# A change to a kernel

A Trainium2 kernel in Tile for eight cores. Each change is traced through the code before it is run; then its result is given, and at the end why.

## The inputs

From the reference program:

~~~python
kernel_name = 'mk_adj_ffn_d1_adj_256_592363'
~~~

The reference program's inputs, by name, type and shape, before any split over the cores:

~~~text
x: bfloat16 [2708, 256]
adj: bfloat16 [2708, 2708]
L0_gnn_gat_W: bfloat16 [3, 256, 256]
L0_gnn_gat_a: bfloat16 [3, 512, 1]
L0_gnn_edge_Wih: bfloat16 [768, 256]
L0_gnn_edge_Whh: bfloat16 [768, 256]
L0_gnn_edge_bih: bfloat16 [768]
L0_gnn_edge_bhh: bfloat16 [768]
L0_gnn_node_Wih: bfloat16 [768, 256]
L0_gnn_node_Whh: bfloat16 [768, 256]
L0_gnn_node_bih: bfloat16 [768]
L0_gnn_node_bhh: bfloat16 [768]
L0_ffn_Wr: bfloat16 [256, 8]
L0_ffn_br: bfloat16 [8]
L0_ffn_W1: bfloat16 [8, 256, 512]
L0_ffn_b1: bfloat16 [8, 512]
L0_ffn_W2: bfloat16 [8, 512, 256]
L0_ffn_b2: bfloat16 [8, 256]
L0_ffn_gamma: bfloat16 [256]
L0_ffn_beta: bfloat16 [256]
~~~

## The kernel

This version passes the check below. Lines that stand in the diff are not repeated here, as marked.

~~~python
import ml_dtypes
import numpy as np
import concourse.bass as bass
from concourse import mybir
from concourse.alu_op_type import AluOpType as OP
from concourse.masks import make_identity
from concourse.mybir import ActivationFunctionType as AF
N, H, NH, F, E = 2708, 256, 3, 512, 8
R = 340
NB = 22
RT = [(0, 128), (128, 128), (256, 84)]
BIG = 1e30
GROUP = [list(range(8))]
f32, bf = mybir.dt.float32, mybir.dt.bfloat16
UNITS = [(t, i, 128, [(i, 128 * t, 0, 128)]) for t in range(2) for i in range(NH)]
UNITS += [(2, 3, 126, [(0, 256, 0, 84), (1, 256, 84, 42)]), (3, 4, 126, [(1, 298, 0, 42), (2, 256, 42, 84)])]
def cb(b):
    return 128 * b if b < 21 else N - 128
def input_shard_spec():
    return {}
def _consts():
# ... lines 22 to 36 stand in the diff
    x, adj, out = ins["x"], ins["adj"], outs[0]
    AXX = mybir.AxisListType.X
    pid = nc.partition_id()
    last = pid // 7
    def within(e, lo, hi):
        return nc.s_assert_within(e, lo, hi, skip_runtime_bounds_check_because="pid is below 8")
    start = [within(pid * R + 128 * t - last * 12, 0, N - RT[t][1]) for t in range(3)]
# ... lines 44 to 50 stand in the diff
        tc.sbuf_pool(name="tmp", bufs=2) as tmp,
        tc.psum_pool(name="ps", bufs=4) as ps,
        tc.psum_pool(name="pg", bufs=2) as pg,
        tc.psum_pool(name="pa", bufs=1) as pa,
    ):
# ... lines 56 to 85 stand in the diff
        def rsqrt(dst, src, p, k):
            G.tensor_scalar(out=dst, in0=src, scalar1=1e-5, scalar2=None, op0=OP.add)
            G.tensor_tensor(out=dst, in0=dst, in1=nhalf[0:p, 0:k], op=OP.pow)
        def layer_stats(src, mvs, rs, k):
# ... lines 90 to 225 stand in the diff
        Y.dma_start(out=Wrb[:], in_=ins["L0_ffn_Wr"][:, :].rearrange("(h p) e -> p h e", p=128))
        brb = w.tile([128, E], bf, name="brb")
        Y.dma_start(out=brb[:], in_=ins["L0_ffn_br"][:].partition_broadcast(128))
        gbb = w.tile([128, 2, H], bf, name="gbb")
        Y.dma_start(out=gbb[:, 0], in_=ins["L0_ffn_gamma"][:].partition_broadcast(128))
        Y.dma_start(out=gbb[:, 1], in_=ins["L0_ffn_beta"][:].partition_broadcast(128))
        rm_d = np.zeros((8, 128, 3), ml_dtypes.bfloat16)
        for r in range(8):
            for t, (o, n) in enumerate(RT):
                for p in range(n):
                    rm_d[r, p, t] = 0.0 if (r == 7 and o + p < 12) else 1.0
        rmt = nc.inline_tensor(rm_d, name="rowmask")
        rmf = w.tile([128, 3], bf, name="rmf")
# ... lines 239 to 245 stand in the diff
        x2 = w.tile([128, 3, H], f32, name="x2")
        G.memset(x2[:, 2], 0.0)
        def neighbour_sum():
            for b_ in range(2):
                nsp = pa.tile([128, 512], f32, name=f"nsp{b_}", tag=["rz", "nn"][b_])
                for b in range(NB):
                    T.matmul(nsp[:, 0:R], lhsT=hb[:, b, 128 * b_ : 128 * b_ + 128], rhs=A_T[:, b], start=(b == 0), stop=(b == NB - 1))
                S.copy(nsT[:, b_], nsp[:, 0:R])
        def gru_prep():
            layer_stats(X6[:, 3:6], mv[:, 3:6], rstd[:, 3:6], 3)
            for t in range(3, 6):
                V.tensor_scalar(out=hh[:, t], in0=X6[:, t], scalar1=mv[:, t, 0:1], scalar2=rstd[:, t : t + 1], op0=OP.subtract, op1=OP.mult)
            tp = bank("tph", bf)
            for b_ in range(2):
                for t in range(3):
                    T.transpose(tp[:, 128 * (3 * b_ + t) : 128 * (3 * b_ + t) + 128], hh[:, 3 + t, 128 * b_ : 128 * b_ + 128], ident[:])
            S.copy(hT[:].rearrange("p a t c -> p (a t c)"), tp[:, 0:768])
            for k in range(4):
                for b_ in range(2):
                    tp = bank("tpg", bf)
                    for q in range(6):
                        T.transpose(tp[:, 128 * q : 128 * q + 128], gru[:, k, q, 128 * b_ : 128 * b_ + 128], ident[:])
                    S.copy(gT[:, k, b_], tp[:, 0:768])
        def gru_cell(k, t, inT, base, dst):
            o, n = RT[t]
            rz = pa.tile([128, 512], f32, name="rz", tag="rz")
            nn = pa.tile([128, 512], f32, name="nn", tag="nn")
            T.matmul(rz[0:n], lhsT=ones[0:2, 0:n], rhs=brow[:, k, 0], start=True, stop=False)
            T.matmul(nn[0:n], lhsT=ones[0:2, 0:n], rhs=brow[:, k, 1], start=True, stop=False)
            for b_ in range(2):
                T.matmul(rz[0:n], lhsT=hT[:, b_, t, 0:n], rhs=gT[:, 2 * k + 1, b_, 0:512], start=False, stop=False)
                T.matmul(nn[0:n, 256:512], lhsT=hT[:, b_, t, 0:n], rhs=gT[:, 2 * k + 1, b_, 512:768], start=False, stop=False)
            for b_ in range(2):
                T.matmul(rz[0:n], lhsT=inT(b_), rhs=gT[:, 2 * k, b_, 0:512], start=False, stop=(b_ == 1))
                T.matmul(nn[0:n, 0:256], lhsT=inT(b_), rhs=gT[:, 2 * k, b_, 512:768], start=False, stop=(b_ == 1))
            th = tmp.tile([128, 512], bf, name="th")
            S.activation(out=th[0:n], in_=rz[0:n], func=AF.Tanh, scale=0.5)
            u = tmp.tile([128, H], f32, name="u")
            V.scalar_tensor_tensor(out=u[0:n], in0=th[0:n, 0:256], scalar=1.0, in1=nn[0:n, 256:512], op0=OP.add, op1=OP.mult)
            V.scalar_tensor_tensor(out=u[0:n], in0=u[0:n], scalar=0.5, in1=nn[0:n, 0:256], op0=OP.mult, op1=OP.add)
            nt = tmp.tile([128, H], bf, name="nt")
            S.activation(out=nt[0:n], in_=u[0:n], func=AF.Tanh)
            zg = tmp.tile([128, H], bf, name="zg")
            V.tensor_scalar(out=zg[0:n], in0=th[0:n, 256:512], scalar1=0.5, scalar2=0.5, op0=OP.mult, op1=OP.add)
            dd = tmp.tile([128, H], bf, name="dd")
            V.tensor_tensor(out=dd[0:n], in0=hh[0:n, 3 + t], in1=nt[0:n], op=OP.subtract)
            V.tensor_tensor(out=dd[0:n], in0=dd[0:n], in1=zg[0:n], op=OP.mult)
            V.tensor_tensor(out=dd[0:n], in0=dd[0:n], in1=nt[0:n], op=OP.add)
            V.scalar_tensor_tensor(out=dst[0:n, t], in0=dd[0:n], scalar=dcol[0:n, t : t + 1], in1=base, op0=OP.mult, op1=OP.add)
        def edge_gru(t):
            o, n = RT[t]
            gru_cell(0, t, lambda b_: nsT[:, b_, o : o + n], X6[0:n, 3 + t], xe)
        mv2 = w.tile([128, 3, 2], f32, name="mv2")
        rs2 = w.tile([128, 3], f32, name="rs2")
        tf = xe
        tb = w.tile([128, 3, H], bf, name="tb")
        tT = w.tile([128, 2, 3, 128], bf, name="tT")
        rmb = w.tile([128, 3, 128], bf, name="rmb")
        G.tensor_copy(rmb[:], rmf[:].unsqueeze(2).broadcast_to([128, 3, 128]))
        def second_norm(t):
            layer_stats(x2[:, t : t + 1], mv2[:, t : t + 1], rs2[:, t : t + 1], 1)
            V.tensor_scalar(out=tb[:, t], in0=x2[:, t], scalar1=mv2[:, t, 0:1], scalar2=rs2[:, t : t + 1], op0=OP.subtract, op1=OP.mult)
            V.tensor_scalar(out=tf[:, t], in0=x2[:, t], scalar1=mv2[:, t, 0:1], scalar2=rs2[:, t : t + 1], op0=OP.subtract, op1=OP.mult)
            tp = bank("tpt", bf)
            for b_ in range(2):
                T.transpose(tp[:, 128 * b_ : 128 * b_ + 128], tb[:, t, 128 * b_ : 128 * b_ + 128], ident[:])
            S.copy(tT[:, :, t], tp[:, 0:256].rearrange("p (a c) -> p a c", a=2))
        GT = w.tile([128, NH, 2, R], bf, name="GT")
        esT = w.tile([128, 2, R], bf, name="esT")
# ... lines 315 to 353 stand in the diff
            gn = tmp.tile([128, H], bf, name="gn")
            S.activation(out=gn[0:n], in_=gp[0:n], func=AF.Copy, scale=iden[0:n, u : u + 1])
            gt = bank("gt", bf)
            for b_ in range(2):
                T.transpose(gt[:, 128 * b_ : 128 * b_ + n], gn[0:n, 128 * b_ : 128 * b_ + 128], ident[0:n, 0:n])
            gt3 = gt[:, 0:256].rearrange("p (a c) -> p a c", a=2)
            for i, r0, p0, m in parts:
                S.copy(GT[:, i, :, r0 : r0 + m], gt3[:, :, p0 : p0 + m])
        def node(t):
            o, n = RT[t]
            ep = bank("ep")
            ep3 = ep[:, 0:256].rearrange("p (a c) -> p a c", a=2)
            for a_ in range(2):
                for i in range(NH):
                    for b_ in range(2):
                        T.matmul(ep3[:, a_, 0:n], lhsT=gw[:, i, b_, 128 * a_ : 128 * a_ + 128], rhs=GT[:, i, b_, o : o + n], start=(i + b_ == 0), stop=(i + b_ == 3))
            S.mul(esT[:, :, o : o + n], ep3[:, :, 0:n], 1.0 / NH)
# ... lines 371 to 400 stand in the diff
        for e in range(E):
            Y.dma_start(out=W1[:, e], in_=ins["L0_ffn_W1"][e].rearrange("(h p) f -> p h f", p=128))
        for e in range(E):
            Y.dma_start(out=W2[:, e], in_=ins["L0_ffn_W2"][e].rearrange("(q p) d -> p q d", p=128))
        tpb = bank("tpb", bf)
        T.transpose(tpb[:, 0:32], b1q[:], ident[0:32, 0:32])
        b1T = w.tile([128, E, 4], f32, name="b1T")
# ... lines 408 to 414 stand in the diff
        for b_ in range(2):
            for t in range(3):
                T.matmul(csp[:, 128 * b_ : 128 * b_ + 128], lhsT=tb[:, t, 128 * b_ : 128 * b_ + 128], rhs=rmb[:, t], start=(t == 0), stop=(t == 2))
        csb = ov.tile([128, 2, 128], f32, name="csb", offset=46336)
        V.tensor_copy(csb[:].rearrange("p a c -> p (a c)"), csp[:, 0:256])
        lgp = bank("lgp")
        for b_ in range(2):
            T.matmul(lgp[:, 0:E], lhsT=csb[:, b_], rhs=Wr[:, b_], start=(b_ == 0), stop=(b_ == 1))
        lgs = w.tile([128, E], f32, name="lgs")
        V.tensor_copy(lgs[:], lgp[:, 0:E])
        lga = w.tile([128, 8, E], f32, name="lga")
        gather(lga[:], lgs[:], "R p f -> S p R f")
        tTf = tT[:].rearrange("p a t c -> p a (t c)")
        rt = w.tile([128, 16, 8], f32, name="rt")
        V.tensor_reduce(out=rt[:, 0], in_=lga[:].rearrange("p s e -> p e s"), axis=AXX, op=OP.add)
        V.scalar_tensor_tensor(out=rt[:, 1], in0=rt[:, 0], scalar=1.0 / N, in1=brb[:], op0=OP.mult, op1=OP.add)
        def softmax8(dst, src, c):
            V.tensor_reduce(out=rt[:, 10, c : c + 1], in_=src, axis=AXX, op=OP.max, negate=True)
            S.activation(out=dst, in_=src, func=AF.Exp, bias=rt[:, 10, c : c + 1], accum_out=rt[:, 11, c : c + 1])
            V.reciprocal(rt[:, 12, c : c + 1], rt[:, 11, c : c + 1])
            V.tensor_scalar(out=dst, in0=dst, scalar1=rt[:, 12, c : c + 1], scalar2=None, op0=OP.mult)
        softmax8(rt[:, 2], rt[:, 1], 0)
        cap = float(np.ceil(N * 1.25 / E))
        V.tensor_scalar(out=rt[:, 3], in0=rt[:, 2], scalar1=float(N), scalar2=cap, op0=OP.mult, op1=OP.max)
        V.reciprocal(rt[:, 4], rt[:, 3])
        V.scalar_tensor_tensor(out=rt[:, 5], in0=rt[:, 4], scalar=cap, in1=rt[:, 2], op0=OP.mult, op1=OP.mult)
        softmax8(rt[:, 6], rt[:, 5], 1)
        S.activation(out=warm[:], in_=rt[:, 6, 0:1], func=AF.Gelu)
        V.max(rt[:, 7], rt[:, 6])
        ix = w.tile([128, 8], mybir.dt.uint32, name="ix")
        V.max_index(ix[:], rt[:, 7], rt[:, 6])
        wt = w.tile([128, 4], f32, name="wt")
        V.tensor_tensor(out=wt[:, 0:1], in0=rt[:, 7, 0:1], in1=rt[:, 7, 1:2], op=OP.subtract)
        S.activation(out=wt[:, 1:2], in_=wt[:, 0:1], func=AF.Tanh, scale=0.5)
        V.tensor_scalar(out=wt[:, 2:3], in0=wt[:, 1:2], scalar1=0.5, scalar2=0.5, op0=OP.mult, op1=OP.add)
        V.tensor_scalar(out=wt[:, 3:4], in0=wt[:, 1:2], scalar1=-0.5, scalar2=0.5, op0=OP.mult, op1=OP.add)
        W1s = late[:, 0:2048].rearrange("p (k h f) -> p k h f", k=2, h=2)
        W2s = late[:, 2048:4096].rearrange("p (k q d) -> p k q d", k=2, q=4)
        b1s = w.tile([128, 2, 4], f32, name="b1s")
        b2s = w.tile([1, 2, H], bf, name="b2s")
        for k in range(2):
            ev = V.value_load(ix[0:1, k : k + 1], min_val=0, max_val=E - 1)
            V.tensor_copy(W1s[:, k].unsqueeze(1), W1[:, bass.ds(ev, 1)])
            V.tensor_copy(b1s[:, k].unsqueeze(1), b1T[:, bass.ds(ev, 1)])
            V.tensor_scalar(out=W2s[:, k].unsqueeze(1), in0=W2[:, bass.ds(ev, 1)], scalar1=wt[:, 2 + k : 3 + k], scalar2=None, op0=OP.mult)
            V.tensor_scalar(out=b2s[:, k].unsqueeze(1), in0=b2r[:, bass.ds(ev, 1)], scalar1=wt[0:1, 2 + k : 3 + k], scalar2=None, op0=OP.mult)
        yps = [pa.tile([128, 512], f32, name="yp0", tag="rz"), pa.tile([128, 512], f32, name="yp1", tag="nn")]
        yp = [yps[0][:, 0:256], yps[1][:, 0:256], pg.tile([128, H], f32, name="yp2", tag="g")[:]]
        hid = ov.tile([128, 2, 4, 384], bf, name="hid", offset=47360)
        for t, (o, n) in enumerate(RT):
            for k in range(2):
                T.matmul(yp[t][0:n], lhsT=ones[0:1, 0:n], rhs=b2s[:, k], start=(k == 0), stop=False)
        for k in range(2):
            for q in range(4):
                hp = bank("hp")
                for b_ in range(2):
                    T.matmul(hp[:, 0:R], lhsT=W1s[:, k, b_, 128 * q : 128 * q + 128], rhs=tTf[:, b_, 0:R], start=(b_ == 0), stop=(b_ == 1))
                S.activation(out=hid[:, k, q, 0:R], in_=hp[:, 0:R], func=AF.Gelu, bias=b1s[:, k, q : q + 1])
                for t, (o, n) in enumerate(RT):
                    T.matmul(yp[t][0:n], lhsT=hid[:, k, q, o : o + n], rhs=W2s[:, k, q], start=False, stop=(k == 1 and q == 3))
        fin = ov.tile([128, 3, H], bf, name="fin", offset=53504)
        G.memset(fin[:, 2], 0.0)
        yt = ov.tile([128, 3, H], f32, name="yt", offset=55040)
        mv3 = w.tile([128, 3, 2], f32, name="mv3")
        rs3 = w.tile([128, 3], f32, name="rs3")
        for t, (o, n) in enumerate(RT):
            G.tensor_tensor(out=x2[0:n, t], in0=x2[0:n, t], in1=gbb[0:n, 1], op=OP.add)
        oall = w.tile([128, 8, 3, H], bf, name="oall", tag="hall")
        for t, (o, n) in enumerate(RT):
            V.tensor_tensor(out=yt[0:n, t], in0=yp[t][0:n], in1=tf[0:n, t], op=OP.add)
            st6 = tmp.tile([128, 6], f32, name="stn")
            V.bn_stats(out=st6[0:n], in_=yt[0:n, t])
            V.bn_aggr(out=mv3[0:n, t], in_=st6[0:n])
            rsqrt(rs3[0:n, t : t + 1], mv3[0:n, t, 1:2], n, 1)
            V.tensor_scalar(out=yt[0:n, t], in0=yt[0:n, t], scalar1=mv3[0:n, t, 0:1], scalar2=rs3[0:n, t : t + 1], op0=OP.subtract, op1=OP.mult)
            V.tensor_tensor(out=yt[0:n, t], in0=yt[0:n, t], in1=gbb[0:n, 0], op=OP.mult)
            V.tensor_tensor(out=fin[0:n, t], in0=yt[0:n, t], in1=x2[0:n, t], op=OP.add)
        gather(oall[:].rearrange("p s t k -> p s (t k)"), fin[:].rearrange("p t k -> p (t k)"), "R p f -> S p R f")
        body = out[0 : 7 * R, :].rearrange("(s r) d -> r s d", r=R)
        for t, (o, n) in enumerate(RT):
            Y.dma_start(out=body[o : o + n], in_=oall[0:n, 0:7, t])
            skip = 12 if t == 0 else 0
            base = N - R + o
            S.dma_start(out=out[base + skip : base + n, :], in_=oall[skip:n, 7, t])
~~~

## The check

Each version is built for the chip and then run in the instruction-level simulator with its race detector on. The run must end, and the outputs must be finite and agree with the reference within bounds. A version can fail by a data race, a semaphore race, a deadlock, NaN or inf, wrong values, a read of memory that it has not written, or a refusal by the build. The simulator fills memory that was never written with NaN and refuses most reads of bytes that still belong to an earlier tile. Tile gives a tile its slot at its first write; tiles of one tag take their slots in the order in which the code first writes them, while other ready work may be reordered; a deadlock over slots is found when the kernel is built.

## Change 1, to the kernel above

~~~diff
--- before.py
+++ after.py
@@ -22,15 +22,23 @@
     c = np.zeros((128, 5 * 128 + 168), np.float32)
     for u in UNITS:
         for i, r0, p0, n in u[3]:
-            for row in (i, 3 + i):
-                c[row, 128 * u[1] + p0 : 128 * u[1] + p0 + n] = -1.0
+            for row in (i, 6 + i):
+                c[row, 128 * u[1] + p0 : 128 * u[1] + p0 + n] = 1.0
     for k, u in enumerate(UNITS[6:]):
         pat = c[:, 640 + 84 * k : 724 + 84 * k]
         pat[:] = 1.0
         for i, r0, p0, n in u[3]:
             for j in range(n):
                 pat[p0 + j, r0 - 256 + j] = 0.0
-    return c.astype(ml_dtypes.bfloat16)
+    d = np.zeros((128, 128 + 7), np.float32)
+    d[:, 0:128] = np.eye(128)
+    for g in range(4):
+        for i in range(3):
+            for l in range(2):
+                d[32 * g + 3 * l + i, 128 + i] = -1.0
+                d[32 * g + 6 + 3 * l + i, 128 + 3 + i] = -1.0
+        d[32 * g + 12, 128 + 6] = 1.0
+    return c.astype(ml_dtypes.bfloat16), d
 def kernel(tc, ins, outs):
     nc = tc.nc
     V, S, G, T, Y = nc.vector, nc.scalar, nc.gpsimd, nc.tensor, nc.sync
@@ -44,7 +52,7 @@
     start42 = within(pid * R + 298 - last * 12, 0, N - 42)
     lnst = [within(pid * 384 + 128 * t - last * (2688 + 128 * t - 2580), 0, N - 128) for t in range(3)]
     shift = within(12 - last * 12, 0, 12)
-    cblob_d = nc.inline_tensor(_consts(), name="cblob")
+    cblob_d, cblobf_d = (nc.inline_tensor(c, name=f"cblob{k}") for k, c in enumerate(_consts()))
     with (
         tc.sbuf_pool(name="w", bufs=1) as w,
         tc.sbuf_pool(name="ov", bufs=1) as ov,
@@ -56,30 +64,38 @@
         def bank(name, dt=f32):
             return ps.tile([128, 512 if dt == f32 else 1024], dt, name=name, tag="sc")
         X6 = w.tile([128, 6, H], bf, name="X6")
-        G.memset(X6[:, 5, :], 0.0)
         gw = w.tile([128, NH, 2, H], bf, name="gw")
-        Y.dma_start(out=gw[:], in_=ins["L0_gnn_gat_W"][:, :, :].rearrange("i (h p) g -> p i h g", p=128))
+        S.dma_start(out=gw[:], in_=ins["L0_gnn_gat_W"][:, :, :].rearrange("i (h p) g -> p i h g", p=128))
         aq = w.tile([12, 128], bf, name="aq")
-        Y.dma_start(out=aq[:], in_=ins["L0_gnn_gat_a"][:, :, :].rearrange("i (q p) o -> (i q) (p o)", p=128))
+        S.dma_start(out=aq[:], in_=ins["L0_gnn_gat_a"][:, :, :].rearrange("i (q p) o -> (i q) (p o)", p=128))
         for t in range(3):
-            S.dma_start(out=X6[:, t, :], in_=x[bass.ds(lnst[t], 128), :])
-        A_r = [w.tile([128, N], bf, name=f"A_r{t}") for t in range(4)]
+            Y.dma_start(out=X6[:, t, :], in_=x[bass.ds(lnst[t], 128), :])
+        A_r = [w.tile([128, N], bf, name=f"A_r{t}") for t in range(3)]
         for t, (o, n) in enumerate(RT):
             Y.dma_start(out=A_r[t][0:n, :], in_=adj[bass.ds(start[t], n), :])
         cbl = w.tile([128, 808], bf, name="cbl")
+        cblf = w.tile([128, 135], f32, name="cblf")
+        Y.dma_start(out=cblf[:], in_=cblobf_d[:, :])
         Y.dma_start(out=cbl[:], in_=cblob_d[:, :])
-        for t, (o, n) in enumerate(RT):
-            Y.dma_start(out=X6[0:n, 3 + t, :], in_=x[bass.ds(start[t], n), :])
+        identf, comb = cblf[:, 0:128], cblf[:, 128:135]
         ident = w.tile([128, 128], bf, name="ident")
         make_identity(nc, ident[:])
-        noti = w.tile([128, 128], bf, name="noti")
-        V.tensor_scalar(out=noti[:], in0=ident[:], scalar1=-1.0, scalar2=1.0, op0=OP.mult, op1=OP.add)
         ones = w.tile([128, 128], bf, name="ones")
         G.memset(ones[:], 1.0)
         nhalf = w.tile([128, 4], f32, name="nhalf")
         G.memset(nhalf[:], -0.5)
+        noti = w.tile([128, 128], bf, name="noti")
+        V.tensor_scalar(out=noti[:], in0=ident[:], scalar1=-1.0, scalar2=1.0, op0=OP.mult, op1=OP.add)
         warm = w.tile([128, 1], f32, name="warm")
         S.activation(out=warm[:], in_=ones[:, 0:1], func=AF.Exp)
+        esend = w.tile([12, 176 + 12 + R], f32, name="esend")
+        vown = w.tile([128, 3, 26], bf, name="vown")
+        dcol = w.tile([128, 3], f32, name="dcol")
+        G.memset(vown[:, :, 12:13], 0.0)
+        G.memset(vown[:, :, 25:26], 1.0)
+        G.memset(dcol[:], 0.0)
+        G.memset(esend[:], 0.0)
+        G.memset(X6[:, 5, :], 0.0)
         mv = w.tile([128, 6, 2], f32, name="mv")
         rstd = w.tile([128, 6], f32, name="rstd")
         hh = w.tile([128, 6, H], bf, name="hh")
@@ -90,136 +106,174 @@
             st6 = tmp.tile([128, k, 6], f32, name=f"st{k}")
             for t in range(k):
                 V.bn_stats(out=st6[:, t], in_=src[:, t])
+            for t in range(k):
                 V.bn_aggr(out=mvs[:, t], in_=st6[:, t])
             rsqrt(rs, mvs[:, :, 1], 128, k)
-        layer_stats(X6[:, 0:3], mv[:, 0:3], rstd[:, 0:3], 3)
-        aqp = bank("aqp", bf)
-        T.transpose(aqp[:, 0:12], aq[:], ident[0:12, 0:12])
-        aT = w.tile([128, 12], bf, name="aT")
-        V.tensor_copy(aT[:], aqp[:, 0:12])
-        WT = ov.tile([128, NH, 2, 2, 128], bf, name="WT", offset=42240)
-        wt_flat = WT[:].rearrange("p i a b c -> p (i a b c)")
-        tpw = [bank(f"tpw{k}", bf) for k in range(2)]
-        k = 0
-        for i in range(NH):
-            for a_ in range(2):
-                for b_ in range(2):
-                    T.transpose(tpw[k // 8][:, 128 * (k % 8) : 128 * (k % 8) + 128], gw[:, i, b_, 128 * a_ : 128 * a_ + 128], ident[:])
-                    k += 1
-        S.copy(wt_flat[:, 0:1024], tpw[0][:])
-        V.tensor_copy(wt_flat[:, 1024:1536], tpw[1][:, 0:512])
-        xtp = bank("xtp", bf)
-        for t in range(3):
-            for b_ in range(2):
-                T.transpose(xtp[:, 128 * (2 * t + b_) : 128 * (2 * t + b_) + 128], X6[:, t, 128 * b_ : 128 * b_ + 128], ident[:])
-        xT = w.tile([128, 6, 128], bf, name="xT")
-        V.tensor_copy(xT[:], xtp[:, 0:768].rearrange("p (k c) -> p k c", k=6))
-        wap = bank("wap")
-        for b_ in range(2):
-            for i in range(NH):
-                for a_ in range(2):
-                    T.matmul(wap[:, 6 * b_ + i : 6 * b_ + i + 4 : 3], lhsT=WT[:, i, a_, b_], rhs=aT[:, 4 * i + a_ : 4 * i + a_ + 3 : 2], start=(a_ == 0), stop=(a_ == 1))
-        wahl = w.tile([128, 2, 12], bf, name="wahl")
-        wap3 = wap[:, 0:12].rearrange("p (b k) -> p b k", b=2)
-        V.tensor_copy(wahl[:, :, 0:6], wap3)
-        V.tensor_tensor(out=wahl[:, :, 6:12], in0=wap3, in1=wahl[:, :, 0:6], op=OP.subtract)
-        vp = bank("vp")
-        for t in range(3):
-            for b_ in range(2):
-                T.matmul(vp[:, 12 * t : 12 * t + 12], lhsT=xT[:, 2 * t + b_], rhs=wahl[:, b_], start=(b_ == 0), stop=(b_ == 1))
-        for b_ in range(2):
-            T.matmul(vp[:, 36:48], lhsT=ones[:], rhs=wahl[:, b_], start=(b_ == 0), stop=(b_ == 1))
-        vp4 = vp[:, 0:48].rearrange("p (t h k) -> p t h k", t=4, h=2)
-        vhi = w.tile([128, 4, 6], f32, name="vhi")
-        V.tensor_copy(vhi[:], vp4[:, :, 0])
-        vs4 = w.tile([128, 4, 6], f32, name="vs4")
-        V.tensor_tensor(out=vs4[:], in0=vp4[:, :, 1], in1=vhi[:], op=OP.add)
-        vf = w.tile([128, 3, 6], f32, name="vf")
-        V.tensor_tensor(out=vf[:], in0=mv[:, 0:3, 0:1].broadcast_to([128, 3, 6]), in1=vs4[:, 3:4].broadcast_to([128, 3, 6]), op=OP.mult)
-        V.tensor_tensor(out=vf[:], in0=vs4[:, 0:3], in1=vf[:], op=OP.subtract)
-        V.tensor_tensor(out=vf[:], in0=vf[:], in1=rstd[:, 0:3].unsqueeze(2).broadcast_to([128, 3, 6]), op=OP.mult)
-        vown = w.tile([128, 3, 26], bf, name="vown")
-        G.memset(vown[:, :, 12:13], 0.0)
-        G.memset(vown[:, :, 25:26], 1.0)
-        vfp = vf[:].rearrange("p t (s i) -> p t s i", s=2)
-        vo = vown[:, :, 0:12].rearrange("p t (s l i) -> p t s l i", s=2, l=2)
-        V.tensor_copy(vo[:, :, :, 0], vfp)
-        V.tensor_tensor(out=vo[:, :, :, 1], in0=vfp, in1=vo[:, :, :, 0], op=OP.subtract)
-        S.copy(vown[:, :, 13:19], vown[:, :, 6:12])
-        V.tensor_copy(vown[:, :, 19:25], vown[:, :, 0:6])
-        for t in range(3):
+        def norm_rows(t):
             V.tensor_scalar(out=hh[:, t], in0=X6[:, t], scalar1=mv[:, t, 0:1], scalar2=rstd[:, t : t + 1], op0=OP.subtract, op1=OP.mult)
-        vall = w.tile([128, 8, 3, 26], bf, name="vall")
-        hall = w.tile([128, 8, 3, H], bf, name="hall", tag="hall")
         def gather(dst, src, pat):
             with tc.collective(replica_groups=GROUP, shared_outs=[dst], sems=1) as cc:
                 inc = cc.remote_dma_broadcast_einops(dst, src, remote_sem=cc.sems[0], repeat=pat)
                 cc.wait_inc(cc.sems[0], 16, acquire=[dst])
-        gather(vall[:].rearrange("p s t k -> p s (t k)"), vown[:].rearrange("p t k -> p (t k)"), "R p f -> S p R f")
-        gather(hall[:].rearrange("p s t k -> p s (t k)"), hh[:, 0:3].rearrange("p t k -> p (t k)"), "R p f -> S p R f")
-        vb = vall[:].rearrange("p s t k -> p (s t) k")
-        hb = hall[:].rearrange("p s t k -> p (s t) k")
-        dcol = w.tile([128, 3], f32, name="dcol")
-        G.memset(dcol[:], 0.0)
-        dj = tmp.tile([128, 128], bf, name="dj")
         A_T = w.tile([128, NB, R], bf, name="A_T")
         P_T = ov.tile([128, NB, R], bf, name="P_T", offset=0)
         M_T = ov.tile([128, NB, R], bf, name="M_T", offset=14976)
         dup = 128 - (N - 21 * 128)
-        zp = pg.tile([128, 3, 13], f32, name="zp", tag="g")
-        V.memset(zp[:], 0.0)
-        for t, (o, n) in enumerate(RT):
+        CH = ((0, 8), (8, 8), (16, 6))
+        dj = w.tile([128, 128], bf, name="dj")
+        def adj_diag(t):
+            o, n = RT[t]
             dia = A_r[t][0:n, bass.ds(start[t], n)]
             V.tensor_tensor_reduce(out=dj[0:n, 0:n], in0=dia, in1=ident[0:n, 0:n], scale=1.0, scalar=0.0, op0=OP.mult, op1=OP.add, accum_out=dcol[0:n, t : t + 1])
             V.tensor_tensor(out=dia, in0=dia, in1=noti[0:n, 0:n], op=OP.mult)
-            for b0, nb in ((0, 8), (8, 8), (16, 6)):
-                tp = bank("tpa", bf)
-                tp3 = tp[:].rearrange("p (b c) -> p b c", b=8)
-                for b in range(b0, b0 + nb):
-                    T.transpose(tp3[:, b - b0, 0:n], A_r[t][0:n, cb(b) : cb(b) + 128], ident[0:n, 0:n])
-                S.copy(A_T[:, b0 : b0 + nb, o : o + n], tp3[:, 0:nb, 0:n])
-                V.tensor_scalar(out=P_T[:, b0 : b0 + nb, o : o + n], in0=tp3[:, 0:nb, 0:n], scalar1=0.0, scalar2=None, op0=OP.is_gt)
-                if b0 == 16:
-                    G.memset(A_T[0:dup, 21, o : o + n], 0.0)
-                    G.memset(P_T[0:dup, 21, o : o + n], 0.0)
-                V.tensor_scalar(out=M_T[:, b0 : b0 + nb, o : o + n], in0=A_T[:, b0 : b0 + nb, o : o + n], scalar1=0.0, scalar2=None, op0=OP.is_lt)
-        for t, (o, n) in enumerate(RT):
-            for b in range(NB):
-                T.matmul(zp[0:n, t], lhsT=P_T[:, b, o : o + n], rhs=vb[:, b, 0:13], start=(b == 0), stop=False)
-            for b in range(NB):
-                T.matmul(zp[0:n, t], lhsT=M_T[:, b, o : o + n], rhs=vb[:, b, 13:26], start=False, stop=(b == NB - 1))
-        zs = w.tile([128, 3, 2, 2, 3], f32, name="zs")
-        V.tensor_copy(zs[:].rearrange("p t s l i -> p t (s l i)"), zp[:, :, 0:12])
-        ef = w.tile([128, 3, 2, 3], f32, name="ef")
-        V.tensor_tensor(out=ef[:], in0=zs[:, :, :, 0], in1=zs[:, :, :, 1], op=OP.add)
-        V.scalar_tensor_tensor(out=ef[:], in0=ef[:], scalar=0.2, in1=ef[:], op0=OP.mult, op1=OP.max)
-        ehl = w.tile([128, 3, 2, 2, 3], bf, name="ehl")
-        V.tensor_copy(ehl[:, :, :, 0], ef[:])
-        V.tensor_tensor(out=ehl[:, :, :, 1], in0=ef[:], in1=ehl[:, :, :, 0], op=OP.subtract)
-        etp = bank("etp", bf)
-        for t in range(3):
-            T.transpose(etp[0:12, 128 * t : 128 * t + 128], ehl[:, t].rearrange("p s l i -> p (s l i)"), ident[:])
-        esend = w.tile([12, 12 + R], bf, name="esend")
-        G.memset(esend[:], 0.0)
-        V.tensor_copy(esend[:, bass.ds(shift, R)], etp[0:12, 0:R])
-        L = w.tile([12, 8, R], bf, name="L")
-        gather(L[:], esend[:, 12 : 12 + R], "R p f -> S p R f")
-        Lf = L[:].rearrange("p s c -> p (s c)")
+        def adj_T(t, c):
+            o, n = RT[t]
+            b0, nb = CH[c]
+            tp = bank("tpa", bf)
+            tp3 = tp[:].rearrange("p (b c) -> p b c", b=8)
+            for b in range(b0, b0 + nb):
+                T.transpose(tp3[:, b - b0, 0:n], A_r[t][0:n, cb(b) : cb(b) + 128], ident[0:n, 0:n])
+            dst = A_T[:, b0 : b0 + nb, o : o + n]
+            (V.tensor_copy if c == 2 else S.copy)(dst, tp3[:, 0:nb, 0:n])
+            if c == 2:
+                V.memset(A_T[0:dup, 21, o : o + n], 0.0)
+        def adj_masks(t, c, m_eng):
+            o, n = RT[t]
+            b0, nb = CH[c]
+            src = A_T[:, b0 : b0 + nb, o : o + n]
+            V.tensor_scalar(out=P_T[:, b0 : b0 + nb, o : o + n], in0=src, scalar1=0.0, scalar2=None, op0=OP.is_gt)
+            m_eng.tensor_scalar(out=M_T[:, b0 : b0 + nb, o : o + n], in0=src, scalar1=0.0, scalar2=None, op0=OP.is_lt)
+        zp = pg.tile([128, 512], f32, name="zp", tag="g")
+        def logits(cols, blocks=range(NB)):
+            for m, Z_T in enumerate((P_T, M_T)):
+                for b in blocks:
+                    j = b % 4
+                    T.matmul(zp[32 * j : 32 * j + 13, cols], lhsT=vb[:, b, 13 * m : 13 * m + 13], rhs=Z_T[:, b, cols], start=(m == 0 and b < 4), stop=(m == 1 and b + 4 >= NB), tile_position=(0, 32 * j))
+        vall = w.tile([128, 8, 3, 26], bf, name="vall")
+        hall = w.tile([128, 8, 3, H], bf, name="hall", tag="hall")
+        vb = vall[:].rearrange("p s t k -> p (s t) k")
+        hb = hall[:].rearrange("p s t k -> p (s t) k")
+        L = w.tile([12, 8, 182 + R], f32, name="L")
+        ENG = mybir.EngineType
+        with tc.manual_schedule(engines={ENG.PE, ENG.Activation, ENG.DVE}):
+            layer_stats(X6[:, 0:3], mv[:, 0:3], rstd[:, 0:3], 3)
+            aqp = bank("aqp", bf)
+            T.transpose(aqp[:, 0:12], aq[:], ident[0:12, 0:12])
+            WT = ov.tile([128, NH, 2, 2, 128], bf, name="WT", offset=42240)
+            wt_flat = WT[:].rearrange("p i a b c -> p (i a b c)")
+            tpw = [bank(f"tpw{k}", bf) for k in range(2)]
+            k = 0
+            for i in range(NH):
+                for a_ in range(2):
+                    for b_ in range(2):
+                        T.transpose(tpw[k // 6][:, 128 * (k % 6) : 128 * (k % 6) + 128], gw[:, i, b_, 128 * a_ : 128 * a_ + 128], ident[:])
+                        k += 1
+            aT = w.tile([128, 12], bf, name="aT")
+            V.tensor_copy(aT[:], aqp[:, 0:12])
+            S.copy(wt_flat[:, 0:768], tpw[0][:, 0:768])
+            V.tensor_copy(wt_flat[:, 768:1536], tpw[1][:, 0:768])
+            xtp = bank("xtp", bf)
+            for t in range(3):
+                for b_ in range(2):
+                    T.transpose(xtp[:, 128 * (2 * t + b_) : 128 * (2 * t + b_) + 128], X6[:, t, 128 * b_ : 128 * b_ + 128], ident[:])
+            xT = w.tile([128, 6, 128], bf, name="xT")
+            V.tensor_copy(xT[:], xtp[:, 0:768].rearrange("p (k c) -> p k c", k=6))
+            wap = bank("wap")
+            for b_ in range(2):
+                for i in range(NH):
+                    for a_ in range(2):
+                        T.matmul(wap[:, 6 * b_ + i : 6 * b_ + i + 4 : 3], lhsT=WT[:, i, a_, b_], rhs=aT[:, 4 * i + a_ : 4 * i + a_ + 3 : 2], start=(a_ == 0), stop=(a_ == 1))
+            wahl = w.tile([128, 2, 12], bf, name="wahl")
+            wap3 = wap[:, 0:12].rearrange("p (b k) -> p b k", b=2)
+            V.tensor_copy(wahl[:, :, 0:6], wap3)
+            V.tensor_tensor(out=wahl[:, :, 6:12], in0=wap3, in1=wahl[:, :, 0:6], op=OP.subtract)
+            adj_diag(0)
+            vp = bank("vp")
+            for t in range(3):
+                for b_ in range(2):
+                    T.matmul(vp[:, 12 * t : 12 * t + 12], lhsT=xT[:, 2 * t + b_], rhs=wahl[:, b_], start=(b_ == 0), stop=(b_ == 1))
+            for b_ in range(2):
+                T.matmul(vp[:, 36:48], lhsT=ones[:], rhs=wahl[:, b_], start=(b_ == 0), stop=(b_ == 1))
+            vp4 = vp[:, 0:48].rearrange("p (t h k) -> p t h k", t=4, h=2)
+            vhi = w.tile([128, 4, 6], f32, name="vhi")
+            V.tensor_copy(vhi[:], vp4[:, :, 0])
+            vs4 = w.tile([128, 4, 6], f32, name="vs4")
+            V.tensor_tensor(out=vs4[:], in0=vp4[:, :, 1], in1=vhi[:], op=OP.add)
+            vf = w.tile([128, 3, 6], f32, name="vf")
+            V.tensor_tensor(out=vf[:], in0=mv[:, 0:3, 0:1].broadcast_to([128, 3, 6]), in1=vs4[:, 3:4].broadcast_to([128, 3, 6]), op=OP.mult)
+            V.tensor_tensor(out=vf[:], in0=vs4[:, 0:3], in1=vf[:], op=OP.subtract)
+            V.tensor_tensor(out=vf[:], in0=vf[:], in1=rstd[:, 0:3].unsqueeze(2).broadcast_to([128, 3, 6]), op=OP.mult)
+            vfp = vf[:].rearrange("p t (s i) -> p t s i", s=2)
+            vo = vown[:, :, 0:12].rearrange("p t (s l i) -> p t s l i", s=2, l=2)
+            V.tensor_copy(vo[:, :, :, 0], vfp)
+            V.tensor_tensor(out=vo[:, :, :, 1], in0=vfp, in1=vo[:, :, :, 0], op=OP.subtract)
+            S.copy(vown[:, :, 13:19], vown[:, :, 6:12])
+            V.tensor_copy(vown[:, :, 19:25], vown[:, :, 0:6])
+            gather(vall[:].rearrange("p s t k -> p s (t k)"), vown[:].rearrange("p t k -> p (t k)"), "R p f -> S p R f")
+            for c in range(3):
+                adj_T(0, c)
+            adj_masks(0, 0, G)
+            adj_masks(0, 1, G)
+            adj_masks(0, 2, V)
+            for t in range(3):
+                norm_rows(t)
+            gather(hall[:].rearrange("p s t k -> p s (t k)"), hh[:, 0:3].rearrange("p t k -> p (t k)"), "R p f -> S p R f")
+            adj_diag(1)
+            for c in range(3):
+                adj_T(1, c)
+                adj_masks(1, c, V)
+            V.memset(zp[:], 0.0)
+            logits(slice(0, 256))
+            adj_diag(2)
+            for c in range(3):
+                adj_T(2, c)
+                adj_masks(2, c, V)
+            logits(slice(256, R))
+            zs = w.tile([128, R], f32, name="zs")
+            V.tensor_copy(zs[:], zp[:, 0:R])
+            ez = bank("ez")
+            ez3 = ez[:, 0:21].rearrange("p (t k) -> p t k", t=3)
+            V.memset(ez[:, 14:21], 0.0)
+            for t, (o, n) in enumerate(RT):
+                T.matmul(ez3[0:n, t], lhsT=zs[:, o : o + n], rhs=comb, start=True, stop=True)
+            nef = w.tile([128, 3, 6], f32, name="nef")
+            z6 = w.tile([128, 3, 6], f32, name="z6")
+            V.tensor_copy(z6[:], ez3[:, :, 0:6])
+            V.scalar_tensor_tensor(out=nef[:], in0=z6[:], scalar=0.2, in1=z6[:], op0=OP.mult, op1=OP.min)
+            ehl = w.tile([128, 3, 2, 6], bf, name="ehl")
+            V.tensor_copy(ehl[:, :, 0], nef[:])
+            V.tensor_tensor(out=ehl[:, :, 1], in0=nef[:], in1=ehl[:, :, 0], op=OP.subtract)
+            etp, etf = bank("etp", bf), bank("etf")
+            for t in range(3):
+                T.transpose(etf[0:6, 128 * t : 128 * t + 128], nef[:, t], identf)
+            for t in range(3):
+                T.transpose(etp[0:12, 128 * t : 128 * t + 128], ehl[:, t].rearrange("p l i -> p (l i)"), ident[:])
+            esf, esb = esend[0:6, 176:], esend[:, 0:176].bitcast(bf)
+            V.tensor_copy(esf[:, bass.ds(shift, R)], etf[0:6, 0:R])
+            V.tensor_copy(esb[:, bass.ds(shift, R)], etp[0:12, 0:R])
+            gather(L[:], esend[:, 6:], "R p f -> S p R f")
+        Lf = L[0:6, :, 182:]
         gru = ov.tile([128, 4, 6, H], bf, name="gru", offset=29952)
         V.tensor_copy(gru[0:12, :, 0, 0:1], L[:, 0:4, 0:1])
+        ebs = [ov.tile([128, 8 * R], f32, name=f"eb{k}", offset=46336 + 10880 * k) for k in range(2)]
+        Ld = tc.dram_tile([6, 8 * R], f32, name="Ld")
+        Y.dma_start(out=Ld[:, :].rearrange("i (s c) -> i s c", s=8), in_=Lf)
+        def e_load(s, dst):
+            for i, r0, p0, m in next(u for u in UNITS if u[1] == s)[3]:
+                Y.dma_start(out=dst[p0 : p0 + m], in_=Ld[i, :].partition_broadcast(m))
+        for t, (o, n) in enumerate(RT):
+            Y.dma_start(out=X6[0:n, 3 + t, :], in_=x[bass.ds(start[t], n), :])
         for k, (g_, wn) in enumerate([("edge", "Wih"), ("edge", "Whh"), ("node", "Wih"), ("node", "Whh")]):
             Y.dma_start(out=gru[:, k], in_=ins[f"L0_gnn_{g_}_{wn}"][:, :].rearrange("(q p) f -> p q f", p=128))
         brow = w.tile([2, 2, 2, 512], bf, name="brow")
-        G.memset(brow[:], 0.0)
+        for k in range(2):
+            G.memset(brow[:, k, 1], 0.0)
         for k, g_ in enumerate(["edge", "node"]):
             bih, bhh = ins[f"L0_gnn_{g_}_bih"], ins[f"L0_gnn_{g_}_bhh"]
             for j, b_ in enumerate((bih, bhh)):
                 Y.dma_start(out=brow[j : j + 1, k, 0, :], in_=b_[0:512].unsqueeze(0))
                 Y.dma_start(out=brow[j : j + 1, k, 1, 256 * j : 256 * j + 256], in_=b_[512:768].unsqueeze(0))
-        V.tensor_copy(A_r[3][0:12, 0:1], L[:, 0, 0:1])
         Y.dma_start(out=A_r[2][84:126, :], in_=adj[bass.ds(start[2], 42), :])
-        Y.dma_start(out=A_r[3][0:42, :], in_=adj[bass.ds(start42, 42), :])
-        Y.dma_start(out=A_r[3][42:126, :], in_=adj[bass.ds(start[2], 84), :])
         b1q = w.tile([32, 128], bf, name="b1q")
         Y.dma_start(out=b1q[:], in_=ins["L0_ffn_b1"][:, :].rearrange("e (q p) -> (e q) p", p=128))
         Wrb = w.tile([128, 2, E], bf, name="Wrb")
@@ -239,7 +293,7 @@
         Y.dma_start(out=rmf[:], in_=rmt[bass.ds(pid, 1), :, :].squeeze(0))
         for t in range(2):
             V.tensor_scalar(out=A_r[t][:], in0=A_r[t][:], scalar1=0.0, scalar2=BIG, op0=OP.is_le, op1=OP.mult)
-        gT = ov.tile([128, 4, 2, 768], bf, name="gT", offset=68032)
+        gT = ov.tile([128, 4, 2, 768], bf, name="gT", offset=68096)
         hT = w.tile([128, 2, 3, 128], bf, name="hT")
         nsT = w.tile([128, 2, R], bf, name="nsT")
         xe = w.tile([128, 3, H], f32, name="xe")
@@ -315,39 +369,42 @@
         den = w.tile([128, 8], f32, name="den")
         iden = w.tile([128, 8], f32, name="iden")
         mcol = w.tile([128, 8], f32, name="mcol")
-        ebs = [ov.tile([128, N], f32, name=f"eb{k}", offset=46336 + 10848 * k) for k in range(2)]
         def e_broadcast(s, dst):
-            n = 128 if s < 3 else 126
-            for k, c0 in enumerate(range(0, N, 512)):
-                cn = min(512, N - c0)
+            for k in range(8):
                 eb = bank("eb")
-                T.matmul(eb[0:n, 0:cn], lhsT=cbl[0:12, 128 * s : 128 * s + n], rhs=Lf[:, c0 : c0 + cn], start=True, stop=True)
-                if s == 0 and k % 2:
-                    V.tensor_copy(dst[0:n, c0 : c0 + cn], eb[0:n, 0:cn])
-                else:
-                    S.copy(dst[0:n, c0 : c0 + cn], eb[0:n, 0:cn])
+                T.matmul(eb[:, 0:R], lhsT=cbl[0:12, 128 * s : 128 * s + 128], rhs=L[:, k, 0 : R // 2].bitcast(bf), start=True, stop=True)
+                (V.tensor_copy if k % 2 and s == 0 else S.copy)(dst[:, R * k : R * k + R], eb[:, 0:R])
         scs = [ov.tile([128, N], f32, name=f"sc{k}", offset=10848 * k) for k in range(2)]
-        def unit(u, eb, k):
+        Bts = [ov.tile([128, NB, 128], bf, name="Bt0", offset=21696), w.tile([128, NB, 128], bf, name="Bt1")]
+        ecs = [ov.tile([128, 6, 128], bf, name=f"ec{k}", offset=[27328, 42240][k]) for k in range(2)]
+        def ttr(u, eb, k):
             at, s, n, parts = UNITS[u]
-            sc = scs[k % 2]
-            V.tensor_tensor_reduce(out=sc[0:n], in0=eb[0:n], in1=A_r[at][0:n], scale=1.0, scalar=BIG / 10, op0=OP.add, op1=OP.min, accum_out=mcol[0:n, u : u + 1])
+            V.tensor_tensor_reduce(out=scs[k % 2][0:n], in0=eb[0:n, 0:N], in1=A_r[at][0:n], scale=1.0, scalar=BIG / 10, op0=OP.add, op1=OP.min, accum_out=mcol[0:n, u : u + 1])
+        def exps(u, k):
+            n = UNITS[u][2]
             Et = tmp.tile([128, N], bf, name="Et")
-            S.activation(out=Et[0:n], in_=sc[0:n], func=AF.Exp, scale=-1.0, bias=mcol[0:n, u : u + 1], accum_out=den[0:n, u : u + 1])
-            V.tensor_scalar(out=iden[0:n, u : u + 1], in0=den[0:n, u : u + 1], scalar1=1e-30, scalar2=None, op0=OP.max)
-            V.reciprocal(iden[0:n, u : u + 1], iden[0:n, u : u + 1])
-            Bt = tmp.tile([128, NB, 128], bf, name="Bt")
-            for c, (b0, nb) in enumerate(((0, 8), (8, 8), (16, 6))):
+            S.activation(out=Et[0:n], in_=scs[k % 2][0:n], func=AF.Exp, scale=-1.0, bias=mcol[0:n, u : u + 1], accum_out=den[0:n, u : u + 1])
+            return Et
+        def weigh(u, Et, k):
+            at, s, n, parts = UNITS[u]
+            Bt = Bts[k % 2]
+            for c, (b0, nb) in enumerate(CH):
                 tp = bank("tpe", bf)
                 tp3 = tp[:].rearrange("p (b c) -> p b c", b=8)
                 for b in range(b0, b0 + nb):
                     T.transpose(tp3[:, b - b0, 0:n], Et[0:n, cb(b) : cb(b) + 128], ident[0:n, 0:n])
                 src = tp3
                 if c == 2:
-                    ec = tmp.tile([128, 8, 128], bf, name="ec")
+                    ec = ecs[k % 2]
                     S.copy(ec[:, 0:nb, 0:n], tp3[:, 0:nb, 0:n])
                     src = ec
                 for i, r0, p0, m in parts:
                     (G if c == 2 else V).tensor_tensor(out=Bt[:, b0 : b0 + nb, p0 : p0 + m], in0=src[:, 0:nb, p0 : p0 + m], in1=A_T[:, b0 : b0 + nb, r0 : r0 + m], op=OP.mult)
+            V.tensor_scalar(out=iden[0:n, u : u + 1], in0=den[0:n, u : u + 1], scalar1=1e-30, scalar2=None, op0=OP.max)
+            V.reciprocal(iden[0:n, u : u + 1], iden[0:n, u : u + 1])
+            return Bt
+        def aggregate(u, Bt):
+            at, s, n, parts = UNITS[u]
             gp = pg.tile([128, H], f32, name="gp", tag="g")
             for b in range(NB):
                 T.matmul(gp[0:n], lhsT=Bt[:, b, 0:n], rhs=hb[:, b], start=(b == 0), stop=(b == NB - 1))
@@ -371,30 +428,41 @@
             gru_cell(1, t, lambda b_: esT[:, b_, o : o + n], xe[0:n, t], x2)
             second_norm(t)
         e_broadcast(0, ebs[0])
-        e_broadcast(1, ebs[1])
-        unit(0, ebs[0], 0)
-        neighbour_sum()
-        unit(1, ebs[1], 1)
-        e_broadcast(2, ebs[0])
-        gru_prep()
-        unit(2, ebs[0], 2)
-        edge_gru(0)
-        node(0)
-        unit(5, ebs[0], 3)
-        unit(4, ebs[1], 4)
-        e_broadcast(0, ebs[1])
-        edge_gru(1)
-        unit(3, ebs[1], 5)
-        e_broadcast(3, ebs[0])
-        for k, t in ((0, 2), (1, 3)):
+        order = [(0, 0), (1, 1), (2, 0), (5, 0), (4, 1), (3, 1), (6, 0), (7, 1)]
+        before = {1: [neighbour_sum], 2: [gru_prep], 3: [lambda: edge_gru(0), lambda: node(0)], 5: [lambda: edge_gru(1)], 6: [lambda: node(1)], 7: [lambda: edge_gru(2)]}
+        def mixed_mask(t):
             dia = A_r[t][0:126, bass.ds(start[2], 84)]
+            k = t - 2
             V.tensor_tensor(out=dia, in0=dia, in1=cbl[0:126, 640 + 84 * k : 724 + 84 * k], op=OP.mult)
             V.tensor_scalar(out=A_r[t][0:126], in0=A_r[t][0:126], scalar1=0.0, scalar2=BIG, op0=OP.is_le, op1=OP.mult)
-        node(1)
-        unit(6, ebs[0], 6)
-        edge_gru(2)
-        e_broadcast(4, ebs[1])
-        unit(7, ebs[1], 7)
+        Es, Bs = {}, {}
+        ttr(0, ebs[0], 0)
+        e_broadcast(1, ebs[1])
+        Es[0] = exps(0, 0)
+        for k in range(8):
+            if k < 7:
+                if k == 1:
+                    e_load(2, ebs[0])
+                if k == 2:
+                    A_Y = w.tile([128, N], bf, name="A_Y", tag="A_r0")
+                    Y.dma_start(out=A_Y[0:42, :], in_=adj[bass.ds(start42, 42), :])
+                    Y.dma_start(out=A_Y[42:126, :], in_=adj[bass.ds(start[2], 84), :])
+                    A_r.append(A_Y)
+                if k == 4:
+                    e_load(0, ebs[1])
+                    e_load(3, ebs[0])
+                    mixed_mask(2)
+                if k == 5:
+                    mixed_mask(3)
+                if k == 6:
+                    e_load(4, ebs[1])
+                ttr(order[k + 1][0], ebs[order[k + 1][1]], k + 1)
+            Bs[k] = weigh(order[k][0], Es[k], k)
+            if k < 7:
+                Es[k + 1] = exps(order[k + 1][0], k + 1)
+            aggregate(order[k][0], Bs[k])
+            for f in before.get(k + 1, []):
+                f()
         node(2)
         W1 = ov.tile([128, E, 2, F], bf, name="W1", offset=29952)
         W2 = ov.tile([128, E, 4, H], bf, name="W2", offset=0)
@@ -408,7 +476,7 @@
         V.tensor_copy(b1T[:], tpb[:, 0:32].rearrange("p (e q) -> p e q", e=E))
         Wr = w.tile([128, 2, E], f32, name="Wr")
         V.tensor_copy(Wr[:], Wrb[:])
-        late = ov.tile([128, 6144], bf, name="late", offset=68032)
+        late = ov.tile([128, 6144], bf, name="late", offset=68096)
         b2r = late[0:1, 4096:6144].rearrange("p (e d) -> p e d", e=E)
         Y.dma_start(out=b2r, in_=ins["L0_ffn_b2"][:, :].unsqueeze(0))
         csp = bank("csp")
~~~

### Trace

**Step 1, inventory in diff order.**
- `_consts`: rows `(i, 6 + i)` carry +1.0; a second f32 blob `d` [128, 135] holds an identity and a 7-column `comb`.
- Loads: `gw`, `aq` move to the ACT queue; the tile `A_r[3]` goes; `cblf` arrives; the memsets of `vown`, `dcol` and `esend` move up.
- Front: `adj_diag`, `adj_T`, `adj_masks`, `logits` under `manual_schedule` for PE, ACT, DVE; `zp` becomes a full bank with four column tiles; `L` and `esend` become f32 containers.
- Back: `Ld` in DRAM, `e_load`, a smaller `brow` memset, `ebs` 10880 bytes each, `gT` and `late` at 68096.
- Units split into `ttr`, `exps`, `weigh`, `aggregate`; `A_Y` on tag `A_r0`.

**Step 2, sign and row layout.** `ehl` is now [l, 6], so hi of head i is row i and lo is row 6+i, matching `(i, 6 + i)`. `comb` holds -1 at rows 32g+3l+i (column i) and 32g+6+3l+i (column 3+i); `vown` packs (s, l, i) as 6s+3l+i, which agrees. So `z6` is -e, and `op1=OP.min` of 0.2z and z is -leaky(e). With +1.0 the broadcast gives -leaky(e), as the old -1.0 did. Column 6 is never read afterwards; the old `zs` also took only 12 columns.

**Step 3, `zp` accumulation.** Could a `start` erase a partial sum? For m=0, b=0..3 start quadrants j=0..3; b=4 adds in j=0; m=1 adds; the stops are b=18..21, giving j=2,3,0,1. By the Trainium skill's PSUM page a first matmul clears bits over its bank and the quadrants it writes, so four quadrants are independent. `logits(slice(256, R))` clears again, but columns 0:256 are then finished and only bits, not data, go. Partitions 13..31 of each quadrant hold the zeros of `V.memset(zp[:], 0.0)`, so `zs` is finite everywhere and `comb` is zero there. All four tiles start at row 0, so the row-tile hazard in one bank does not arise.

**Step 4, masks.** `P_T` and `M_T` now derive from `A_T`. Block 21 has dup = 128 - 20 = 108; `V.memset(A_T[0:dup, 21, ...])` precedes the masks, giving 0 in both. `logits(slice(0, 256))` needs only t=0,1, both masked earlier. The GpSimd masks touch only SBUF.

**Step 5, `ez`.** For t=2, n=84, so partitions 84..127 of columns 14:21 are not written by the matmul. `V.memset(ez[:, 14:21], 0.0)` comes first and covers the read of `ez3[:, :, 0:6]`. `zs` and `comb` are both f32; each group is one matmul.

**Step 6, `etp`, `etf`.** The `tile()` calls name etp first, while etf is written first. Does that tangle tag `sc`? Slots go at first write, so etf simply takes the earlier one. Shapes: `nef[:, t]` [128, 6] to 6x128 f32 with `identf`; `ehl` to 12x128 bf16. Both read columns 0:340 of 384 written.

**Step 7, packing.** `esend` has 528 f32 columns: 0:176 viewed as 352 bf16, 176:528 as 352 f32. With shift 12, bf16 data sits at 12..351, which is f32 columns 6..175; f32 data starts at 188. The gather sends `esend[:, 6:]`, 522 columns = 182 + 340 = L's width. So bf16 data is L columns 0:170 and f32 data 182:522, as `L[:, k, 0 : R // 2].bitcast(bf)` and `L[0:6, :, 182:]` read. On core 7, shift 0 drops 12 rows and leaves 12 zeros at the end, written by `G.memset(esend[:], 0.0)`. The copy of `L[:, 0:4, 0:1]` into `gru` reads a bf16 pair as f32: finite halves make a finite word, and the DMA overwrites it.

**Step 8, `manual_schedule` and a slot cycle.** Tag `sc` has four banks. PE writes aqp, tpw0, tpw1, xtp, then wap, which needs one of these four banks to be free. DVE frees aqp's with `V.tensor_copy(aT[:], ...)`, behind only the `bn_stats` and `bn_aggr` of `layer_stats`, which need X6. tpw0's is freed by ACT's copy. In `adj_T(0, c)`, ACT frees c=0,1 and DVE c=2, each ahead of anything waiting on later PE work. The memset of `zp` precedes `logits` in DVE order. No engine waits on work queued behind its own wait.

**Step 9, `ov` bytes.** scs: 0..10832 and 10848..21680; Bt0: 21696..27328; ec0: 27328..28864; gru: 29952..42240; ec1: 42240..43776 (WT dead); ebs: 46336..68096; gT: 68096..80384. The overlaps with P_T and M_T begin only with `ttr(0, ...)` and `weigh`, after both mask uses. Live tiles are disjoint. `ec` holds 6 blocks for nb=6.

**Step 10, SBUF total.** Removed: two Bt (11264), two ec (4096), two dj (512), A_r3 (5416), old L (5440). Added: L 16704, Bt1 5632, cblf 540, about 1400 in esend, 1360 in zs, dj 256. The sum falls slightly.

**Step 11, loop trips.** k=0: `ttr` unit 1 from ebs[1]. k=1: `e_load(2, ebs[0])`, then unit 2. k=2: A_Y is written on tag `A_r0`; is A_r[0] still needed? Units 0, 1, 2 are its only later readers and all are issued, so the slot can be released. Unit 5 reuses ebs[0] with head 2, correct. k=3: unit 4 from ebs[1], head 1. k=4: `e_load(0, ebs[1])` and `e_load(3, ebs[0])`, unit 3. k=5: `mixed_mask(3)` finds the appended `A_r[3]`, unit 6. k=6: `e_load(4, ebs[1])`, unit 7. `Ld` gets 6x2720 before any `e_load`, and `ttr` reads 0:N of 2720. scs, Bts and Et alternate by k, and each earlier reader is already in the code. node(0) follows aggregation of units 0, 1, 2; node(1) follows 5, 4, 3 at k=5; each `edge_gru(t)` precedes its node.

**Step 12, remaining writes.** `brow[:, k, 0]` is filled by two full 512-wide DMAs, so only index 1 needs zeros. X6[:, 5] is zeroed before its 84-row load. WT halves of 768 match k//6.

**Step 13, weighing.** Every suspicion closed. The riskiest new access is the reuse of tag `A_r0` by A_Y, closed by unit 2's `ttr` at k=1 ahead of the write. Residual doubt lies in `manual_schedule` around the collectives, `dram_tile` and `tile_position`. The forecast is a pass.

Verdict before the run: it passes the check (chance of passing: 75 in 100).

### Result

The version passed the check.

## Why change 1 passed

A near version produced NaN or inf:

~~~text
concourse.bass_interp.WorkerFailure: Worker process crashed during simulation: 1 (exit code 1), 6 (exit code 1)
Worker 1 raised bass_rust.NonfiniteError: esend_150 has 10 nan elements, 0.07982120051085569%
(The other workers' errors are in this exception's `raised`, and on stderr.)
~~~

From that version to this one:

~~~diff
--- before.py
+++ after.py
@@ -89,5 +89,5 @@
         warm = w.tile([128, 1], f32, name="warm")
         S.activation(out=warm[:], in_=ones[:, 0:1], func=AF.Exp)
-        esend = w.tile([12, 3 * (12 + R)], bf, name="esend")
+        esend = w.tile([12, 176 + 12 + R], f32, name="esend")
         vown = w.tile([128, 3, 26], bf, name="vown")
         dcol = w.tile([128, 3], f32, name="dcol")
@@ -154,5 +154,5 @@
         vb = vall[:].rearrange("p s t k -> p (s t) k")
         hb = hall[:].rearrange("p s t k -> p (s t) k")
-        L = w.tile([12, 8, 24 + 3 * R], bf, name="L")
+        L = w.tile([12, 8, 182 + R], f32, name="L")
         ENG = mybir.EngineType
         with tc.manual_schedule(engines={ENG.PE, ENG.Activation, ENG.DVE}):
@@ -249,9 +249,9 @@
             for t in range(3):
                 T.transpose(etp[0:12, 128 * t : 128 * t + 128], ehl[:, t].rearrange("p l i -> p (l i)"), ident[:])
-            esf = esend[0:6, 12 + R :].bitcast(f32)
+            esf, esb = esend[0:6, 176:], esend[:, 0:176].bitcast(bf)
             V.tensor_copy(esf[:, bass.ds(shift, R)], etf[0:6, 0:R])
-            V.tensor_copy(esend[:, bass.ds(shift, R)], etp[0:12, 0:R])
-            gather(L[:], esend[:, 12:], "R p f -> S p R f")
-        Lf = L[0:6, :, R + 24 :].bitcast(f32)
+            V.tensor_copy(esb[:, bass.ds(shift, R)], etp[0:12, 0:R])
+            gather(L[:], esend[:, 6:], "R p f -> S p R f")
+        Lf = L[0:6, :, 182:]
         gru = ov.tile([128, 4, 6, H], bf, name="gru", offset=29952)
         V.tensor_copy(gru[0:12, :, 0, 0:1], L[:, 0:4, 0:1])
@@ -373,5 +373,5 @@
             for k in range(8):
                 eb = bank("eb")
-                T.matmul(eb[:, 0:R], lhsT=cbl[0:12, 128 * s : 128 * s + 128], rhs=L[:, k, 0:R], start=True, stop=True)
+                T.matmul(eb[:, 0:R], lhsT=cbl[0:12, 128 * s : 128 * s + 128], rhs=L[:, k, 0 : R // 2].bitcast(bf), start=True, stop=True)
                 (V.tensor_copy if k % 2 and s == 0 else S.copy)(dst[:, R * k : R * k + R], eb[:, 0:R])
         scs = [ov.tile([128, N], f32, name=f"sc{k}", offset=10848 * k) for k in range(2)]
~~~

The tightest spot is `esend`, one tile that carries bf16 and f32 data together. The near version declared it bf16, wrote f32 through `esend[0:6, 12 + R :].bitcast(f32)`, then sent `esend[:, 12:]`. Read as bf16, each f32 word's low half is mantissa bits, and all ones in the exponent position, with any fraction bit below them set, make a NaN.

The message fits that read: 10 elements at 0.0798% means 12528 elements, which is 12 × 1044, and `3 * (12 + R)` less 12 is 1044. That is the element count of `esend[:, 12:]` in bf16, and the gather is the only read of `esend` in the code. The values themselves need not be wrong.

This version declares `esend` f32 and narrows the other part instead: `esb = esend[:, 0:176].bitcast(bf)`. A pair of finite bf16 values read as one f32 takes its exponent from one of the halves, which is not all ones, so the word is finite. `L` is f32 too, and `L[:, k, 0 : R // 2].bitcast(bf)` reads the pairs back in their own type.

The deciding rule, that the simulator judges a read's finiteness in the dtype of the access, is not stated by the message but follows from its element count, which counts bf16 elements of that access, and from the repair, which changes the types and keeps the values. Bytes never written are ruled out by `G.memset(esend[:], 0.0)`.

On a chip. No chip run of this version is shown, and a pass in the simulator leaves that open.

The trace in hindsight. Step 7 came closest to the decision: it recounted 528, 522 and 182 + 340 correctly and stated that finite bf16 halves make a finite f32 word, but only for the copy of `L[:, 0:4, 0:1]` into `gru`. It did not ask the same of the gather's read of `esend`, where the near version broke, and step 13 named `A_Y` as the riskiest access instead. The pass settles the doubt over `manual_schedule`, `dram_tile` and `tile_position` for the build and the simulator. Step 11 relied on `A_r[0]` having tag `A_r0`, which is not printed as an explicit tag.

To carry over. Where one tile carries two dtypes through `bitcast`, check in which dtype each read sees every byte: low halves of f32 words read as bf16 can be NaN, while pairs of finite bf16 values read as f32 stay finite.
